# A change to a kernel

A Trainium2 kernel in raw Bass. Each change is traced through the code before it is run; then its result is given, and at the end why.

## The inputs

From the reference program:

~~~python
kernel_name = 'mk_seq_preln_d1_jaxref_r8_d3fe8d'
_drawn_inputs = setup_inputs
def setup_inputs(seed: int=0):
    np.random.seed(seed)
    _w = jnp.asarray
    def _L0_attn_setup():
        import jax, jax.numpy as jnp
        import numpy as np
        H = 8
        LN_EPS = 1e-05
        key = jax.random.key(seed)
        ks = jax.random.split(key, 4)
        B, S, D = (4, 256, 128)
        x = jax.random.normal(ks[0], (B, S, D), dtype=jnp.float32)
        sc = 1.0 / np.sqrt(D)
        Wq = jax.random.normal(ks[1], (D, D), dtype=jnp.float32) * sc
        Wk = jax.random.normal(ks[2], (D, D), dtype=jnp.float32) * sc
        Wv = jax.random.normal(ks[3], (D, D * H), dtype=jnp.float32) * sc
        return {'x': x, 'Wq': Wq, 'bq': jnp.zeros((D,), jnp.float32), 'Wk': Wk, 'bk': jnp.zeros((D,), jnp.float32), 'Wv': Wv, 'bv': jnp.zeros((D * H,), jnp.float32), 'gamma': jnp.ones((D,), jnp.float32), 'beta': jnp.zeros((D,), jnp.float32)}
    _L0_attn_in = _L0_attn_setup()
    def _L0_ffn_setup():
        import jax, jax.numpy as jnp
        import numpy as np
        NUM_EXPERTS = 8
        TOP_K = 2
        D_MODEL = 128
        D_HID = 512
        BATCH, SEQ = (2, 256)
        key = jax.random.key(seed)
        ks = jax.random.split(key, 5)
        s = 0.02
        return {'x': jax.random.normal(ks[0], (BATCH, SEQ, D_MODEL), dtype=jnp.float32), 'Wg': jax.random.normal(ks[1], (D_MODEL, NUM_EXPERTS), dtype=jnp.float32) * s, 'bg': jnp.zeros((NUM_EXPERTS,), dtype=jnp.float32), 'W0': jax.random.normal(ks[2], (NUM_EXPERTS, D_MODEL, D_HID), dtype=jnp.float32) * s, 'b0': jnp.zeros((NUM_EXPERTS, D_HID), dtype=jnp.float32), 'W1': jax.random.normal(ks[3], (NUM_EXPERTS, D_MODEL, D_HID), dtype=jnp.float32) * s, 'b1': jnp.zeros((NUM_EXPERTS, D_HID), dtype=jnp.float32), 'W2': jax.random.normal(ks[4], (NUM_EXPERTS, D_HID, D_MODEL), dtype=jnp.float32) * s, 'b2': jnp.zeros((NUM_EXPERTS, D_MODEL), dtype=jnp.float32)}
    _L0_ffn_in = _L0_ffn_setup()
    _d = {'L0_attn_x': _L0_attn_in['x'], 'L0_attn_Wq': _L0_attn_in['Wq'], 'L0_attn_bq': _L0_attn_in['bq'], 'L0_attn_Wk': _L0_attn_in['Wk'], 'L0_attn_bk': _L0_attn_in['bk'], 'L0_attn_Wv': _L0_attn_in['Wv'], 'L0_attn_bv': _L0_attn_in['bv'], 'L0_attn_gamma': _L0_attn_in['gamma'], 'L0_attn_beta': _L0_attn_in['beta'], 'L0_ffn_Wg': _L0_ffn_in['Wg'], 'L0_ffn_bg': _L0_ffn_in['bg'], 'L0_ffn_W0': _L0_ffn_in['W0'], 'L0_ffn_b0': _L0_ffn_in['b0'], 'L0_ffn_W1': _L0_ffn_in['W1'], 'L0_ffn_b1': _L0_ffn_in['b1'], 'L0_ffn_W2': _L0_ffn_in['W2'], 'L0_ffn_b2': _L0_ffn_in['b2']}
    _x0 = _d['L0_attn_x']
    _d['L0_attn_x'] = jax.random.normal(jax.random.fold_in(jax.random.key(seed), 1), (2, 2048, 128), dtype=_x0.dtype)
    del _x0
    return _d
def setup_inputs(seed=0):
    import zlib
    import numpy as np
    out = dict(_drawn_inputs(seed))
    spreads = {'L0_attn_bq': (0.0, 0.1),
     'L0_attn_bk': (0.0, 2.0),
     'L0_attn_bv': (0.0, 0.1),
     'L0_attn_gamma': (1.0, 0.2),
     'L0_attn_beta': (0.0, 0.1),
     'L0_ffn_bg': (0.0, 0.1),
     'L0_ffn_b0': (0.0, 0.8),
     'L0_ffn_b1': (0.0, 0.8),
     'L0_ffn_b2': (0.0, 0.493)}
    factors = {'L0_ffn_W0': 6.904, 'L0_ffn_W1': 6.964, 'L0_ffn_W2': 6.312}
    for name, (base, spread) in spreads.items():
        noise = np.random.default_rng([zlib.crc32(name.encode()), seed]).standard_normal(out[name].shape)
        drawn = base * np.exp(spread * noise) if base else spread * noise
        out[name] = jnp.asarray(drawn.astype(out[name].dtype))
    for name, factor in factors.items():
        out[name] = (out[name] * factor).astype(out[name].dtype)
    return out
~~~

## The kernel

This version passes the check below. Parts that the changes do not touch are left out, as marked.

~~~python
from contextlib import ExitStack
import concourse.bass as bass
from concourse import mybir
ALU = mybir.AluOpType
ACT = mybir.ActivationFunctionType
AX = mybir.AxisListType
F32 = mybir.dt.float32
F32R = mybir.dt.float32r
BF16 = mybir.dt.bfloat16
P = 128
BATCH, SEQ, D = 2, 2048, 128
HEADS, DK = 8, 16
EXPERTS, HID = 8, 512
EPS = 1e-5
TOKENS = BATCH * SEQ
TILES = TOKENS // P
GROUPS = TILES // 4
NHEADS = BATCH * HEADS
PAIRS = NHEADS // 2
KEYB = SEQ // P
# ... lines 21 to 23 left out
VW = 32
# ... lines 25 to 28 left out
HC = HID // P
FT = EXPERTS * HC
PER_TILE = STEPS // FT
FIRST = 40
TILES_BESIDE = (STEPS - FIRST) // PER_TILE
STACK_SEM = 16 * 2 * 3
MROW_SEM = 16 * 3 * 4
def wait(eng, sem, n):
    if isinstance(n, tuple):
        base, more, level = n
        if more:
            eng.reg_add(level, base, more)
        eng.wait_ge(sem, level if more else base)
    elif n > 0:
        eng.wait_ge(sem, n)
# ... lines 44 to 67 left out
def in_groups(step, g):
    if 0 <= g < GROUPS:
        step(g)
def load_stack(sp, parts_d, q, k, par, head, landed):
    for part, row, times in ((0, 0, 3), (1, 3 * DK, 2), (2, 5 * DK, 1)):
        end = row + DK * times
        sp.dma_start(q[row:end, par, :], parts_d[0, head, part:part + 1].to_broadcast([times, DK, SEQ])
                     ).then_inc(landed[par], 16)
        sp.dma_start(k[row:end, par, :], parts_d[1, head, 0:times]).then_inc(landed[par], 16)
def load_values(sp, values_d, values, par, head, landed):
    sp.dma_start(values[:, par].rearrange("p k v -> p (k v)"),
                 values_d.rearrange("b h p v -> (b h) p v")[head]).then_inc(landed[par], 16)
def setup_stage(nc, io, scratch, keep, stacks):
    (x, Wq, bq, Wk, bk, Wv, bv, gamma, beta, Wg, bg, b0, b1, b2) = io
    parts_d, values_d = scratch
    (ident, rank, bg_b, wg_hl, b0_c, b1_c, b1h_c, b2_sb, sel, comb3, exponent) = keep
    (q_max, k_max, q_exp, k_exp, values, max_landed, exp_landed, values_landed) = stacks
    with ExitStack() as ctx:
        def sb(name, shape, dt=F32):
            return ctx.enter_context(nc.sbuf_tensor(name, shape, dt))
        def sem(name):
            return ctx.enter_context(nc.semaphore(name))
# ... lines 90 to 99 left out
        b_rows = sb("b_rows", [FT, 2, P])
# ... lines 101 to 104 left out
        part = [[sb(f"part{w}{i}", [P, BATCH, SEQ], BF16) for i in range(3)] for w in "qk"]
        qf, kf = sb("qf", [P, 2, 512]), sb("kf", [P, 2, 512])
        qr, kr = sb("qr", [P, 2, 512]), sb("kr", [P, 2, 512])
        vh = sb("vh", [P, BATCH, HEADS, KEYB, VW])
        ps_t, ps_q, ps_k, ps_v = [
            [ctx.enter_context(nc.psum_tensor(f"ps_{n}{i}", [P, 512], F32)) for i in range(2)]
            for n in "tqkv"]
        x_landed = [sem(f"x_landed{g}") for g in range(GROUPS)]
# ... lines 113 to 117 left out
        qf_done, q1_done, qr_done, q2_done, q3_done = [sem(f"{n}_done") for n in ("qf", "q1", "qr", "q2", "q3")]
        kf_done, k1_done, kr_done, k2_done, k3_done = [sem(f"{n}_done") for n in ("kf", "k1", "kr", "k2", "k3")]
        v_done, vh_zero, vh_one, ident_zero, ident_done, const_zero, const_done = [
            sem(n) for n in ("v_done", "vh_zero", "vh_one", "ident_zero", "ident_done", "const_zero", "const_done")]
        wgh_done, wgl_done, b_cols, b1h_done = [
            sem(n) for n in ("wgh_done", "wgl_done", "b_cols", "b1h_done")]
        parts_written, values_written = [[sem(f"{n}_written{b}") for b in range(BATCH)] for n in ("parts", "values")]
        x_t = x.rearrange("b (n p) d -> p (b n) d", p=P)
        def col(v):
            return v.rearrange("(p a) -> p a", a=1)
        with nc.Block() as block:
            @block.sync
# ... lines 130 to 157 stand in the diff
                nc.gpsimd.memset(ident[:], 0.0).then_inc(ident_zero, 1)
                pool.wait_ge(ident_zero, 1)
                nc.gpsimd.affine_select(out=ident[:], in_=ident[:], compare_op=ALU.not_equal, fill=1.0, base=0,
                                        pattern=[[-1, P]], channel_multiplier=1).then_inc(ident_done, 1)
                nc.gpsimd.memset(exponent[:], -0.5).then_inc(const_done, 1)
                nc.gpsimd.memset(vh[:, :, :, :, DK + 1:VW], 0.0).then_inc(vh_one, 1)
                nc.gpsimd.memset(vh[:, :, :, :, DK:DK + 1], 1.0).then_inc(vh_one, 1)
# ... lines 165 to 169 left out
                def key_rest(g):
                    b, c = g // 4, 512 * (g % 4)
                    pool.wait_ge(k1_done, g + 1)
                    nc.gpsimd.tensor_tensor(kr[:, g % 2, :], kf[:, g % 2, :], part[1][0][:, b, c:c + 512],
                                            ALU.subtract).then_inc(kr_done, 1)
                def key_part3(g):
                    b, c = g // 4, 512 * (g % 4)
                    pool.wait_ge(k2_done, g + 1)
                    nc.gpsimd.tensor_tensor(part[1][2][:, b, c:c + 512], kr[:, g % 2, :],
                                            part[1][1][:, b, c:c + 512], ALU.subtract).then_inc(k3_done, 1)
# ... lines 180 to 190 left out
                for i in range(-3, GROUPS + 1):
# ... lines 192 to 197 left out
            def _(act):
# ... lines 199 to 220 left out
                def first_parts(g):
                    b, c = g // 4, 512 * (g % 4)
                    act.wait_ge(qf_done, g + 1)
                    nc.scalar.activation(part[0][0][:, b, c:c + 512], qf[:, g % 2, :], ACT.Copy).then_inc(q1_done, 1)
                    act.wait_ge(kf_done, g + 1)
                    nc.scalar.activation(part[1][0][:, b, c:c + 512], kf[:, g % 2, :], ACT.Copy).then_inc(k1_done, 1)
                def second_parts(g):
                    b, c = g // 4, 512 * (g % 4)
                    act.wait_ge(qr_done, g + 1)
                    nc.scalar.activation(part[0][1][:, b, c:c + 512], qr[:, g % 2, :], ACT.Copy).then_inc(q2_done, 1)
                    act.wait_ge(kr_done, g + 1)
                    nc.scalar.activation(part[1][1][:, b, c:c + 512], kr[:, g % 2, :], ACT.Copy).then_inc(k2_done, 1)
                for i in range(-3, GROUPS + 1):
# ... lines 234 to 238 left out
                nc.scalar.activation(b0_c[:], ps_t[0][:, 0:FT], ACT.Copy)
                nc.scalar.activation(b1_c[:], ps_t[0][:, FT:2 * FT], ACT.Copy)
                nc.scalar.mul(b1h_c[:], ps_t[0][:, FT:2 * FT], 0.5).then_inc(b1h_done, 1)
            @block.vector
            def _(dve):
                nc.vector.memset(k_exp[ROWS:ROWS + 3, :, :], 1.0)
                def moments(g):
# ... lines 246 to 254 left out
                    nc.vector.tensor_scalar(ve[:, 4 * g:4 * g + 4], mv[:, 4 * g:4 * g + 4, 1], 1.0 + EPS, EPS * EPS,
                                            ALU.mult, ALU.add).then_inc(ve_done, 1)
                def normalise(g):
                    dve.wait_ge(rstd_done, g + 1)
                    for j in range(4 * g, 4 * g + 4):
                        last = nc.vector.tensor_scalar(xs[:, j, :], xs[:, j, :], mv[:, j, 0:1], rstd[:, j:j + 1],
                                                       ALU.subtract, ALU.mult)
                    last.then_inc(xhat_done, 1)
                def query_out(g):
                    dve.wait_ge(q_ps, g + 1)
                    if g >= 2:
                        dve.wait_ge(q1_done, g - 1)
                        dve.wait_ge(qr_done, g - 1)
                    nc.vector.tensor_scalar(qf[:, g % 2, :], ps_q[g % 2][:], bq_c[:], float(DK) ** -0.5,
                                            ALU.add, ALU.mult).then_inc(qf_done, 1)
                def values_out(g):
                    dve.wait_ge(v_ps, g + 1)
                    for j in range(4):
                        last = nc.vector.tensor_tensor(
                            vh[:, g // 4, :, 4 * (g % 4) + j, 0:DK],
                            ps_v[g % 2][:, D * j:D * j + D].rearrange("p (h v) -> p h v", v=DK),
                            bv_sum[:].rearrange("p (h v) -> p h v", v=DK), ALU.add)
                    last.then_inc(v_done, 1)
                def query_rest(g):
                    b, c = g // 4, 512 * (g % 4)
                    dve.wait_ge(q1_done, g + 1)
                    if g >= 2:
                        dve.wait_ge(q2_done, g - 1)
                        dve.wait_ge(q3_done, g - 1)
                    nc.vector.tensor_tensor(qr[:, g % 2, :], qf[:, g % 2, :], part[0][0][:, b, c:c + 512],
                                            ALU.subtract).then_inc(qr_done, 1)
                def query_part3(g):
                    b, c = g // 4, 512 * (g % 4)
                    dve.wait_ge(q2_done, g + 1)
                    dve.wait_ge(qr_done, g + 1)
                    nc.vector.tensor_tensor(part[0][2][:, b, c:c + 512], qr[:, g % 2, :],
                                            part[0][1][:, b, c:c + 512], ALU.subtract).then_inc(q3_done, 1)
                for i in range(-3, GROUPS + 1):
# ... lines 293 to 314 left out
            def _(pe):
# ... lines 316 to 323 left out
                def projections(g):
# ... lines 325 to 336 left out
                    if g >= 2:
                        pe.wait_ge(v_done, g - 1)
# ... lines 339 to 343 left out
                for i in range(-3, GROUPS + 1):
# ... lines 345 to 347 left out
                for i in range(2):
                    last = nc.tensor.transpose(ps_t[0][:, FT * i:FT * i + FT], b_rows[:, i, :], ident[0:FT, 0:FT])
                last.then_inc(b_cols, 1)
def main_stage(nc, x, weights, out, scratch, keep, stacks):
    parts_d, values_d = scratch
    (ident, rank, bg_b, wg_hl, b0_c, b1_c, b1h_c, b2_sb, sel, comb3, exponent) = keep
    (q_max, k_max, q_exp, k_exp, values, max_landed, exp_landed, values_landed) = stacks
    W0, W1, W2 = weights
    with ExitStack() as ctx:
        def sb(name, shape, dt=F32):
            return ctx.enter_context(nc.sbuf_tensor(name, shape, dt))
        def sem(name):
            return ctx.enter_context(nc.semaphore(name))
# ... lines 361 to 379 left out
        next_h, next_l = sb("next_h", [P, 512], F32R), sb("next_l", [P, 512], F32R)
# ... lines 381 to 388 left out
        comb_b = sb("comb_b", [P, 2, 512])
        hid, gate = sb("hid", [P, 4, 512]), sb("gate", [P, 2, 512])
        hid_h, hid_l = sb("hid_h", [P, 2, 512], F32R), sb("hid_l", [P, 2, 512], F32R)
        y_sum, y_scaled = w_raw[:, 0, :], w_raw[:, 1, :]
# ... lines 393 to 395 left out
        ps_o, ps_g, ps_u, ps_y = [ctx.enter_context(nc.psum_tensor(n, [P, 512], F32))
                                  for n in ("ps_o", "ps_g", "ps_u", "ps_y")]
# ... lines 398 to 400 left out
            sem(n) for n in ("fold_done", "fold_t", "neg_done", "m1_done", "negr_done", "m2_done", "m_ready")]
        score_ps, probs_done, pv_done, o_done = sem("score_ps"), sem("probs_done"), sem("pv_done"), sem("o_done")
        w_landed = [sem(f"w_landed{i}") for i in range(2)]
        wh_done, w_done = sem("wh_done"), sem("w_done")
        names = ("xin_landed o_turned den_done att_done xres_done st_done mv_done ve_done rs_done xhat_done xt_ps h_moved l_moved "
                 "xth_done xtl_done logit_ps lsum_done logit_done top1_done hit1_done pick1_done rank1_done sel1_done "
                 "rest_done top2_done hit2_done pick2_done rank2_done sel2_done gap_done gexp_done gsum_done "
                 "gate1_done gate2_done mix1_done mix2_done comb_done comb_ps comb_t_done comb1_done comb_r_done "
                 "comb2_done comb3_done b2_ps y_init bcast_ps bcast_done gate_ps up_ps gate_done "
                 "silu_done hid_done hi_done lo_done y_ps y_scaled_done y_done final_ps base_done out_done").split()
        S = {n: sem("e_" + n) for n in names}
        out_stored = sem("out_stored")
        x_pairs = x.rearrange("b s d -> (b s) d").rearrange("(f h c q) d -> f h q c d", h=2, c=4, q=64)
        out_pairs = out.rearrange("b s d -> (b s) d").rearrange("(f h c q) d -> f h q c d", h=2, c=4, q=64)
        def alone(f, back, n=0):
            return isinstance(f.p, int) and (f.p - back, n) >= (PAIRS - 2, TILES_BESIDE)
        def expert_summed(f, t, back):
            e = (t - FIRST - 23) // 16
            late = 2 if alone(f, back, 4 * e + 4) else 0
            return e if 0 <= e < EXPERTS and (t - FIRST - 23 - late) % 16 == 0 else None
        def down_tile(f, t, back):
            late = alone(f, back, (t - FIRST) // PER_TILE)
            m, rest = divmod(t - FIRST - 10 - 2 * late, PER_TILE)
            done = late and f.p - back == PAIRS - 2 and m < TILES_BESIDE - 2
            return m if 0 <= m < FT and rest == 0 and not done else None
        def gate_bank(f, back, n):
            return ps_m[0] if alone(f, back, n) and n % 2 else ps_g
        def up_bank(f, back, n):
            return ps_m[1] if alone(f, back, n) and n % 2 else ps_u
# ... lines 430 to 433 left out
        def other_bank(f):
            return ps_s[0] if isinstance(f.p, int) and f.p >= PAIRS else ps_u
        other_readers = {PAIRS: {5: ("bcast_done", 54), 9: ("att_done", 15), 17: ("att_done", 16),
                                 21: ("bcast_done", 55), 25: ("xtl_done", 8), 33: ("lsum_done", 8),
                                 37: ("bcast_done", 56), 49: ("comb_t_done", 8), 53: ("bcast_done", 57),
                                 57: ("out_done", 7), 65: ("y_init", 8), 81: ("bcast_done", 58),
                                 97: ("bcast_done", 59), 113: ("bcast_done", 60)},
                         PAIRS + 1: {1: ("bcast_done", 61), 17: ("bcast_done", 62), 33: ("bcast_done", 63),
                                     53: ("bcast_done", 64)}}
        block = ctx.enter_context(nc.Block())
        @block.sync
        def _(sp):
            def load_for_max(pair, h):
                wait(sp, max_ps, pair(STEPS, HSTEPS * (h - 1)))
                load_stack(sp, parts_d, q_max, k_max, h % 2, pair.number(2, h), max_landed)
            def load_for_exp(pair, h):
                wait(sp, score_ps, pair(STEPS, HSTEPS * (h - 1)))
                load_stack(sp, parts_d, q_exp, k_exp, h % 2, pair.number(2, h), exp_landed)
                wait(sp, pv_done, pair(2 * KEYB, KEYB * (h - 1)))
                load_values(sp, values_d, values, h % 2, pair.number(2, h), values_landed)
            def load_m_rows(pair, h):
                wait(sp, m_ready, pair(2, h + 1))
                for i in range(3):
                    row = q_exp[ROWS + i:ROWS + i + 1, h % 2, :].rearrange("a (c q s) -> a q c s", q=4, s=32)
                    for q in range(4):
                        sp.dma_start(row[:, q], m_parts[32 * q:32 * q + KEYB, h % 2, i, :]
                                     ).then_inc(mrow_landed[h % 2], 16)
            def body(pair, attention, experts, tail):
                if experts:
                    wait(sp, S["b2_ps"], pair(1, -1))
                    for h in range(2):
                        sp.dma_start(x_in[64 * h:64 * h + 64], x_pairs[pair.number(1, -1), h]
                                     ).then_inc(S["xin_landed"], 16)
                last = isinstance(pair.p, int) and pair.p == PAIRS - 1
                if attention:
                    if not last:
                        load_for_max(pair, 2)
                    load_for_exp(pair, 1)
                    load_m_rows(pair, 1)
                if tail:
                    wait(sp, S["out_done"], pair(1, -1))
                    for h in range(2):
                        sp.dma_start(out_pairs[pair.number(1, -2), h], out_sb[64 * h:64 * h + 64]
                                     ).then_inc(out_stored, 16)
                if attention:
                    if not last:
                        load_for_max(pair, 3)
# ... lines 481 to 486 stand in the diff
        @block.tensor
        def _(pe):
            def max_block(pair, s):
                head, par = s // HSTEPS, s // HSTEPS % 2
                c, j = s % HSTEPS // QC, s % QC
                if s % HSTEPS == 0:
                    wait(pe, max_landed[par], pair(STACK_SEM, STACK_SEM * (head // 2 + 1)))
                wait(pe, max_done, pair(STEPS, s - (3 if beside_nothing(pair) else 1)))
                nc.tensor.matmul(max_bank(pair, s)[:], q_max[0:ROWS, par, P * c:P * c + P],
                                 k_max[0:ROWS, par, 512 * j:512 * j + 512], start=True,
                                 stop=True).then_inc(max_ps, 1)
            def score_block(pair, s):
                par, t, j = s // HSTEPS, s % HSTEPS // QC, s % QC
                if s % HSTEPS == 0:
                    wait(pe, exp_landed[par], pair(STACK_SEM, STACK_SEM))
                    wait(pe, mrow_landed[par], pair(MROW_SEM, MROW_SEM))
                wait(pe, probs_done, pair(STEPS, s - 1))
                nc.tensor.matmul(ps_s[s % 2][:], k_exp[0:ROWS + 3, par, P * t:P * t + P],
                                 q_exp[0:ROWS + 3, par, 512 * j:512 * j + 512], start=True,
                                 stop=True).then_inc(score_ps, 1)
            def value_products(pair, k):
                par, t = k // KEYB % 2, k % KEYB
                if t == 0:
                    wait(pe, values_landed[par], pair(16, 16))
                    wait(pe, o_done, pair(2, k // KEYB))
                wait(pe, probs_done, pair(STEPS, QC * k + QC))
                for j in range(QC):
                    last = nc.tensor.matmul(ps_o[VW * j:VW * j + VW, :], values[:, par, t, :],
                                            probs[:, k % 2, j, :], start=(t == 0), stop=(t == KEYB - 1),
                                            tile_position=(0, VW * j))
# ... lines 517 to 521 left out
            def tile_products(f, t, back):
                def at(each, more):
                    return f(each, more - back * each)
                n, kind = (t - FIRST) // PER_TILE, (t - FIRST) % PER_TILE
                if 0 <= n < FT and kind == 1:
                    e, c = n // HC, P * (n % HC)
                    if n == 0:
                        wait(pe, S["h_moved"], at(1, 1))
# ... lines 530 to 532 left out
                    second = alone(f, back, n - 1)
                    wait(pe, S["gate_done"], at(FT, n - second))
                    product(gate_bank(f, back, n)[:], w_h[1][:, e, c:c + P], w_l[1][:, e, c:c + P], xt_h[:], xt_l[:],
                            True, True).then_inc(S["gate_ps"], 1)
                if 0 <= n < FT and kind == 3:
                    e, c = n // HC, P * (n % HC)
                    reader = {3: ("out_done", at(1, 0)), 4: ("y_init", at(1, 1))}
                    reader.update({HC * i + 2: ("bcast_done", at(EXPERTS, i + 1)) for i in range(EXPERTS)})
                    if alone(f, back, n):
                        reader = {}
                    else:
                        reader.update({(STEPS + step - FIRST) // PER_TILE: user for step, user in (
                            (5, ("att_done", at(2, 3))), (9, ("att_done", at(2, 4))), (21, ("xtl_done", at(1, 2))),
                            (25, ("lsum_done", at(1, 2))), (37, ("comb_t_done", at(1, 2))))})
                    if n in reader:
                        wait(pe, S[reader[n][0]], reader[n][1])
                    wait(pe, S["hid_done"], at(FT, n - alone(f, back, n - 1)))
                    product(up_bank(f, back, n)[:], w_h[0][:, e, c:c + P], w_l[0][:, e, c:c + P], xt_h[:], xt_l[:],
                            True, True).then_inc(S["up_ps"], 1)
                m = down_tile(f, t, back)
                if m is not None:
# ... lines 554 to 560 stand in the diff
            def other_products(f, t, back):
                def at(each, more):
                    return f(each, more - back * each)
                ps = other_bank(f)
                def bank_is_free():
                    if ps is ps_u:
                        wait(pe, S["hid_done"], at(FT, (t - FIRST) // PER_TILE))
# ... lines 568 to 582 left out
                if t == 21:
# ... lines 584 to 587 left out
                    last.then_inc(S["xt_ps"], 1)
                if t == 25:
                    bank_is_free()
                    wait(pe, S["xth_done"], at(1, 1))
                    wait(pe, S["xtl_done"], at(1, 1))
                    for c in range(4):
                        for i, a in enumerate((next_h, next_l)):
# ... lines 595 to 604 left out
                e = (t - FIRST - 9) // 16
                if 0 <= e < EXPERTS and (t - FIRST) % 16 == 9:
# ... lines 607 to 610 left out
                if t == FIRST + 17:
                    bank_is_free()
                    nc.tensor.matmul(ps[:], b2_sb[:], comb_t, start=True, stop=True).then_inc(S["b2_ps"], 1)
                if t == FIRST + 13 + STEPS:
                    bank_is_free()
                    wait(pe, S["y_done"], at(EXPERTS, EXPERTS))
                    for c in range(4):
                        last = nc.tensor.transpose(ps[:, P * c:P * c + P], y_sum[:, P * c:P * c + P], ident[:])
                    last.then_inc(S["final_ps"], 1)
            def body(pair, attention, experts, tail):
                if isinstance(pair.p, int) and pair.p == PAIRS:
                    wait(pe, max_done, STEPS * PAIRS)
                for s in range(STEPS):
# ... lines 624 to 627 left out
                    late = s - 1 if beside_nothing(pair) else s
                    if late % QC == 0 and (late > 0 and attention or late == 0 and experts):
                        value_products(pair, late // QC - 1)
                    for step in (tile_products, other_products):
                        if tail:
                            step(pair, s + STEPS, 2)
                        if experts:
# ... lines 635 to 639 left out
        def _(act):
# ... lines 641 to 644 left out
                    wait(act, pv_done, pair(2 * KEYB, k - 1))
                nc.scalar.activation(probs[:, k % 2, j, :], ps_s[s % 2][:], ACT.Exp).then_inc(probs_done, 1)
            def copy_sums(pair, h):
                wait(act, pv_done, pair(2 * KEYB, KEYB * (h + 1)))
                wait(act, S["o_turned"], pair(2, 0 if h == 0 else -2))
                nc.scalar.activation(o_sb[:, h % 2, :], ps_o[:], ACT.Copy).then_inc(o_done, 1)
# ... lines 651 to 666 stand in the diff
                    wait(act, S["y_scaled_done"], at(EXPERTS, e - 1))
                    nc.scalar.activation(comb_b[:, e % 2, :], other_bank(f)[:], ACT.Copy, scale=0.5
                                         ).then_inc(S["bcast_done"], 1)
                if t == FIRST:
                    wait(act, S["up_ps"], at(FT, 0))
                    wait(act, S["xtl_done"], at(1, 1))
                    nc.scalar.activation(xt_l[:], next_l[:], ACT.Copy).then_inc(S["l_moved"], 1)
                if t == FIRST + 18:
                    wait(act, S["b2_ps"], at(1, 1))
                    act.wait_ge(w_done, 3 * EXPERTS)
                    nc.scalar.activation(y_sum, other_bank(f)[:], ACT.Copy).then_inc(S["y_init"], 1)
            def after_exponential(f, t, back):
                def at(each, more):
                    return f(each, more - back * each)
                n, kind = (t - FIRST) // PER_TILE, (t - FIRST) % PER_TILE
                if 0 <= n < FT and kind == 3:
                    wait(act, S["silu_done"], at(FT, n - 1))
                    nc.scalar.activation(gate[:, n % 2, :], gate_bank(f, back, n)[:], ACT.Identity, bias=b1_c[:, n:n + 1]
                                         ).then_inc(S["gate_done"], 1)
                n -= 1
                if 0 <= n < FT and kind == 1 and not alone(f, back, n + 1):
                    wait(act, S["hid_done"], at(FT, n + 1))
                    wait(act, S["y_ps"], at(FT, n - 1))
                    nc.scalar.activation(hid_h[:, n % 2, :], hid[:, n % 4, :], ACT.Copy).then_inc(S["hi_done"], 1)
                if t == 31:
                    wait(act, S["gap_done"], at(1, 1))
                    nc.scalar.activation(gap_exp[:], gap[:], ACT.Exp).then_inc(S["gexp_done"], 1)
                if t == 100:
                    wait(act, S["xres_done"], at(1, 1))
                    wait(act, out_stored, at(32, 0))
# ... lines 697 to 706 stand in the diff
                        after_exponential(pair, s + STEPS, 2)
                    if experts:
                        after_exponential(pair, s, 1)
                    if s == 0 and experts:
                        copy_sums(pair, -1)
                    if s == HSTEPS + beside_nothing(pair) and attention:
# ... lines 713 to 715 left out
        def _(dve):
# ... lines 717 to 724 left out
            def row_maxima(pair, head, step):
# ... lines 726 to 734 left out
                if step == 2:
                    wait(dve, fold_t, pair(2, head + 1))
                    wait(dve, negr_done, pair(2, head))
                    nc.vector.tensor_scalar(negmax[:], rowmax_t[:], -1.0, None, ALU.mult).then_inc(neg_done, 1)
# ... lines 739 to 756 left out
            def expert_steps(f, t, back):
                def at(each, more):
                    return f(each, more - back * each)
# ... lines 760 to 774 left out
                if t in (18, 19):
                    after("rs_done")
                    for c in (0, 1) if t == 18 else (2, 3):
                        ts(x_hat[:, c, :], x_res[:, c, :], mv[:, c, 0:1], rstd[:, c:c + 1],
                           ALU.subtract, ALU.mult).then_inc(S["xhat_done"], 1)
                if t == 22:
                    after("xth_done")
                    after("l_moved", 1, 0)
                    tt(next_l[:], other_bank(f)[:], next_h[:].bitcast(F32), ALU.subtract).then_inc(S["xtl_done"], 1)
# ... lines 784 to 793 left out
                if t == 29:
                    after("sel1_done")
                    vec.scalar_tensor_tensor(out=rest[:], in0=hit1[:], scalar=-3.0e38, in1=logits[:],
                                             op0=ALU.mult, op1=ALU.add).then_inc(S["rest_done"], 1)
# ... lines 798 to 807 left out
                if t == 34:
                    after("gate2_done")
                    after("sel2_done")
                    tt(sel2[:], hit2[:], per_tile(gate2), ALU.mult).then_inc(S["mix2_done"], 1)
# ... lines 812 to 823 left out
            def before_max(f, t, back):
                def at(each, more):
                    return f(each, more - back * each)
# ... lines 827 to 830 left out
                if t == FIRST:
                    after("up_ps", FT, 0)
                    after("xth_done")
                    vec.tensor_copy(xt_h[:], next_h[:]).then_inc(S["h_moved"], 1)
                n, kind = (t - FIRST) // PER_TILE - 1, (t - FIRST) % PER_TILE
                if 0 <= n < FT and kind == 0:
                    after("gate_done", FT, n + 1)
                    vec.scalar_tensor_tensor(out=hid[:, n % 4, :], in0=hid[:, n % 4, :], scalar=1.0,
                                             in1=gate[:, n % 2, :], op0=ALU.add, op1=ALU.mult
                                             ).then_inc(S["silu_done"], 1)
                    after("up_ps", FT, n + 1)
                    after("silu_done", FT, n + 1)
                    vec.scalar_tensor_tensor(out=hid[:, n % 4, :], in0=up_bank(f, back, n)[:], scalar=b0_c[:, n:n + 1],
                                             in1=hid[:, n % 4, :], op0=ALU.add, op1=ALU.mult
                                             ).then_inc(S["hid_done"], 1)
                if 0 <= n < FT and kind == 0 and alone(f, back, n + 1):
                    after("hid_done", FT, n + 1)
                    after("y_ps", FT, n - 1)
                    vec.tensor_copy(hid_h[:, n % 2, :], hid[:, n % 4, :]).then_inc(S["hi_done"], 1)
                if t in (6, 10):
                    half = (t - 6) // 4
                    after("o_turned", 2, half + 1)
                    sums = other_bank(f)[:].rearrange("p (a c j) -> p a c j", a=4, j=VW)
                    vec.reciprocal(inv_den[:, 4 * half:4 * half + 4, :], sums[:, :, :, DK]).then_inc(S["den_done"], 1)
                    after("den_done", 2, half + 1)
                    dst = x_hat[:].rearrange("p c (a j) -> p a c j", j=DK)
                    for a in range(4):
                        inv = inv_den[:, 4 * half + a, :].unsqueeze(2).to_broadcast([P, 4, DK])
# ... lines 859 to 865 stand in the diff
                    tt(y_scaled, ps_y[:], comb_b[:, e % 2, :], ALU.mult).then_inc(S["y_scaled_done"], 1)
                if t == 26:
                    after("logit_ps")
                    vec.tensor_reduce(logits[:], other_bank(f)[:, 0:8 * EXPERTS].rearrange("p (c w e) -> p c e w", c=4, w=2),
                                      AX.X, ALU.add).then_inc(S["lsum_done"], 1)
                if t == 27:
                    after("logit_done")
                    vec.tensor_reduce(top1[:], logits[:], AX.X, ALU.max).then_inc(S["top1_done"], 1)
                if t == 28:
                    after("hit1_done")
                    tt(sel1[:], hit1[:], rank[:], ALU.mult).then_inc(S["pick1_done"], 1)
# ... lines 877 to 882 left out
                if t == 31:
                    after("hit2_done")
                    tt(sel2[:], hit2[:], rank[:], ALU.mult).then_inc(S["pick2_done"], 1)
# ... lines 886 to 891 left out
                if t == 34:
                    after("gate1_done")
                    tt(gate2[:], gate1[:], gap_exp[:], ALU.mult).then_inc(S["gate2_done"], 1)
                    tt(sel1[:], hit1[:], per_tile(gate1), ALU.mult).then_inc(S["mix1_done"], 1)
# ... lines 896 to 899 left out
                if t == 38:
                    after("comb_ps")
                    vec.tensor_copy(comb_t, other_bank(f)[0:EXPERTS, :]).then_inc(S["comb_t_done"], 1)
                if t == FIRST + 14 + STEPS:
                    after("final_ps")
                    after("base_done")
                    tt(out_sb[:], other_bank(f)[:].rearrange("p (c d) -> p c d", c=4), out_sb[:],
                       ALU.add).then_inc(S["out_done"], 1)
# ... lines 908 to 912 left out
            def body(pair, attention, experts, tail):
                for s in range(STEPS):
                    if experts:
# ... lines 916 to 918 left out
                    if experts and s == 15:
# ... lines 920 to 925 left out
                    if tail:
                        expert_steps(pair, s + STEPS, 2)
                    if experts:
                        expert_steps(pair, s, 1)
# ... lines 930 to 938 left out
        def _(pool):
            def expert_steps(f, t, back):
                def at(each, more):
                    return f(each, more - back * each)
                if t == 11:
                    wait(pool, S["att_done"], at(2, 2))
                    wait(pool, S["base_done"], at(1, 0))
                    wait(pool, S["xin_landed"], at(32, 32))
                    nc.gpsimd.tensor_tensor(x_res[:], x_hat[:], x_in[:], ALU.add).then_inc(S["xres_done"], 1)
                if t == 16:
                    wait(pool, S["ve_done"], at(1, 1))
                    nc.gpsimd.tensor_tensor(rstd[:], ve[:], exponent[:, 0:4], ALU.pow).then_inc(S["rs_done"], 1)
                if t == 42:
                    wait(pool, S["comb1_done"], at(1, 1))
                    nc.gpsimd.tensor_tensor(comb_r[:], comb_t, comb3[0:EXPERTS, :], ALU.subtract
                                            ).then_inc(S["comb_r_done"], 1)
                n = (t - FIRST) // PER_TILE - 1
                if 0 <= n < FT and (t - FIRST) % PER_TILE == 1:
                    wait(pool, S["hi_done"], at(FT, n + 1))
                    nc.gpsimd.tensor_tensor(hid_l[:, n % 2, :], hid[:, n % 4, :], hid_h[:, n % 2, :].bitcast(F32),
# ... lines 959 to 964 stand in the diff
                        wait(pool, S["y_init"], at(1, 1))
                    nc.gpsimd.tensor_tensor(y_sum, y_sum, y_scaled, ALU.add).then_inc(S["y_done"], 1)
            def body(pair, attention, experts, tail):
                for s in range(STEPS):
                    if tail:
                        expert_steps(pair, s + STEPS, 2)
                    if experts:
                        expert_steps(pair, s, 1)
            def load(i):
                w, e = i // EXPERTS, i % EXPERTS
                if i >= 2:
                    pool.wait_ge(w_done, i - 1)
                src = (W0[e], W1[e], W2[e].rearrange("(c p) d -> p c d", p=P))[w]
                dst = w_raw[:, i % 2, :]
                if w == 2:
                    dst = dst.rearrange("p (c d) -> p c d", c=HC)
                pool.dma_start(dst, src).then_inc(w_landed[i % 2], 16)
            load(0)
            for i in range(3 * EXPERTS):
# ... lines 984 to 987 left out
                nc.gpsimd.tensor_scalar(w_h[w][:, e, :], w_raw[:, i % 2, :], 1.0, 0.0, ALU.mult,
# ... lines 989 to 993 left out
def block_kernel(nc, x, Wq, bq, Wk, bk, Wv, bv, gamma, beta, Wg, bg, W0, b0, W1, b1, W2, b2, out):
    parts_d = nc.dram_tensor("parts_scratch", [2, NHEADS, 3, DK, SEQ], BF16).ap()
    values_d = nc.dram_tensor("values_scratch", [BATCH, HEADS, P, KEYB * VW], F32).ap()
    with ExitStack() as ctx:
        def sb(name, shape, dt=F32):
            return ctx.enter_context(nc.sbuf_tensor(name, shape, dt))
        keep = (sb("ident", [P, P]), sb("rank", [P, 4, EXPERTS]), sb("bg_b", [P, EXPERTS]),
                sb("wg_hl", [P, 2, EXPERTS], F32R),
                sb("b0_c", [P, FT]), sb("b1_c", [P, FT]), sb("b1h_c", [P, FT]),
                sb("b2_sb", [EXPERTS, D]), sb("sel", [96, EXPERTS, P], BF16), sb("comb3", [96, 512], BF16),
                sb("exponent", [P, 4]))
        stacks = (sb("q_max", [P, 2, SEQ], BF16), sb("k_max", [P, 2, SEQ], BF16),
                  sb("q_exp", [P, 2, SEQ], BF16), sb("k_exp", [P, 2, SEQ], BF16),
                  sb("values", [P, 2, KEYB, VW]),
                  *[[ctx.enter_context(nc.semaphore(f"{name}_landed{i}")) for i in range(2)]
                    for name in ("max", "exp", "values")])
        setup_stage(nc, (x, Wq, bq, Wk, bk, Wv, bv, gamma, beta, Wg, bg, b0, b1, b2), (parts_d, values_d), keep,
                    stacks)
        main_stage(nc, x, (W0, W1, W2), out, (parts_d, values_d), keep, stacks)
# ... lines 1013 to 1015 left out
def kernel(**inputs):
# ... lines 1017 to 1026 left out
    out = nc.dram_tensor("out_dram", (BATCH, SEQ, D), F32, kind="ExternalOutput").ap()
# ... lines 1028 to 1030 left out
~~~

## The check

Each version is built for the chip and then run in the instruction-level simulator with its race detector on. The run must end, and the outputs must be finite and agree with the reference within bounds. A version can fail by a data race, a semaphore race, a deadlock, NaN or inf, wrong values, a read of memory that it has not written, or a refusal by the build. The simulator fills memory that was never written with NaN and refuses most reads of bytes that still belong to an earlier tile.

## Change 1, to the kernel above

~~~diff
--- before.py
+++ after.py
@@ -130,28 +130,26 @@
             def _(sp):
                 for g in range(GROUPS):
                     sp.dma_start(xs[:, 4 * g:4 * g + 4, :], x_t[:, 4 * g:4 * g + 4, :]).then_inc(x_landed[g], 16)
-                for g in range(GROUPS):
-                    b, c = g // 4, 512 * (g % 4)
+                for b in range(BATCH):
                     heads = slice(HEADS * b, HEADS * b + HEADS)
-                    for i, (sq, sk) in enumerate(((q1_done, k1_done), (q2_done, k2_done), (q3_done, k3_done))):
-                        for w, done in ((0, sq), (1, sk)):
-                            sp.wait_ge(done, g + 1)
-                            sp.dma_start(parts_d[w, heads, i, :, c:c + 512], part[w][i][:, b, c:c + 512]
-                                         ).then_inc(parts_written[b], 16)
-                    if g % 4 == 3:
-                        if b == 0:
-                            sp.wait_ge(parts_written[0], 16 * 6 * 4)
+                    for first, groups in ((0, 2), (2, 1), (3, 1)):
+                        done = 4 * b + first + groups
+                        cols = slice(512 * first, 512 * (first + groups))
+                        for i, (sq, sk) in enumerate(((q1_done, k1_done), (q2_done, k2_done), (q3_done, k3_done))):
+                            for w, part_done in ((0, sq), (1, sk)):
+                                sp.wait_ge(part_done, done)
+                                sp.dma_start(parts_d[w, heads, i, :, cols], part[w][i][:, b, cols]
+                                             ).then_inc(parts_written[b], 16)
+                        if b == 0 and first == 3:
+                            sp.wait_ge(parts_written[0], 16 * 6 * 3)
                             load_stack(sp, parts_d, q_max, k_max, 0, 0, max_landed)
-                            load_stack(sp, parts_d, q_exp, k_exp, 0, 0, exp_landed)
-                            load_stack(sp, parts_d, q_max, k_max, 1, 1, max_landed)
-                    sp.wait_ge(v_done, g + 1)
-                    k = 4 * (g % 4)
-                    sp.dma_start(values_d[b].rearrange("h p (k v) -> p h k v", v=VW)[:, :, k:k + 4, :],
-                                 vh[:, b, :, k:k + 4, :]).then_inc(values_written[b], 16)
-                sp.wait_ge(values_written[0], 16 * 4)
-                load_values(sp, values_d, values, 0, 0, values_landed)
-                sp.wait_ge(parts_written[1], 16 * 6 * 4)
-                sp.wait_ge(values_written[1], 16 * 4)
+                        sp.wait_ge(v_done, done)
+                        keys = slice(4 * first, 4 * (first + groups))
+                        sp.dma_start(values_d[b].rearrange("h p (k v) -> p h k v", v=VW)[:, :, keys, :],
+                                     vh[:, b, :, keys, :]).then_inc(values_written[b], 16)
+                sp.wait_ge(values_written[0], 16 * 3)
+                sp.wait_ge(parts_written[1], 16 * 6 * 3)
+                sp.wait_ge(values_written[1], 16 * 3)
                 sp.wait_ge(keep_landed, 16 * 4)
             @block.gpsimd
             def _(pool):
@@ -481,6 +479,8 @@
                         load_for_exp(pair, 2)
                         load_m_rows(pair, 2)
             start = Pair(sp, 0)
+            load_for_exp(start, 0)
+            load_for_max(start, 1)
             load_m_rows(start, 0)
             over_pairs(sp, body)
             sp.wait_ge(out_stored, 32 * PAIRS)
@@ -554,7 +554,6 @@
                     e, c = m // HC, m % HC
                     if c == 0:
                         wait(pe, S["y_scaled_done"], at(EXPERTS, e))
-                    wait(pe, S["hi_done"], at(FT, m + 1))
                     wait(pe, S["lo_done"], at(FT, m + 1))
                     product(ps_y[:], w_h[2][:, e, P * c:P * c + P], w_l[2][:, e, P * c:P * c + P],
                             hid_h[:, m % 2, :], hid_l[:, m % 2, :], c == 0, c == HC - 1).then_inc(S["y_ps"], 1)
@@ -651,16 +650,16 @@
             def before_exponential(f, t, back):
                 def at(each, more):
                     return f(each, more - back * each)
+                if t == 22:
+                    wait(act, S["xt_ps"], at(1, 1))
+                    wait(act, S["h_moved"], at(1, 0))
+                    nc.scalar.activation(next_h[:], other_bank(f)[:], ACT.Copy).then_inc(S["xth_done"], 1)
                 n, kind = (t - FIRST) // PER_TILE, (t - FIRST) % PER_TILE
                 if 0 <= n < FT and kind == 2:
                     wait(act, S["gate_ps"], at(FT, n + 1))
                     wait(act, S["lo_done"], at(FT, n - 3))
                     nc.scalar.activation(hid[:, n % 4, :], gate_bank(f, back, n)[:], ACT.Tanh, bias=b1h_c[:, n:n + 1],
                                          scale=0.5)
-                if t == 22:
-                    wait(act, S["xt_ps"], at(1, 1))
-                    wait(act, S["h_moved"], at(1, 0))
-                    nc.scalar.activation(next_h[:], other_bank(f)[:], ACT.Copy).then_inc(S["xth_done"], 1)
                 e = (t - FIRST - 10) // 16
                 if 0 <= e < EXPERTS and (t - FIRST) % 16 == 10:
                     wait(act, S["bcast_ps"], at(EXPERTS, e + 1))
@@ -697,10 +696,10 @@
                     nc.scalar.activation(out_sb[:], x_res[:], ACT.Copy).then_inc(S["base_done"], 1)
             def body(pair, attention, experts, tail):
                 for s in range(STEPS):
+                    if experts:
+                        before_exponential(pair, s, 1)
                     if tail:
                         before_exponential(pair, s + STEPS, 2)
-                    if experts:
-                        before_exponential(pair, s, 1)
                     if attention:
                         exponentials(pair, s)
                     if tail:
@@ -859,7 +858,7 @@
                         last = tt(dst[:, 4 * half + a], sums[:, a, :, 0:DK], inv, ALU.mult)
                     last.then_inc(S["att_done"], 1)
                 e = expert_summed(f, t, back)
-                if e is not None:
+                if e is not None and alone(f, back, HC * (e + 1)):
                     after("y_ps", FT, HC * (e + 1))
                     after("bcast_done", EXPERTS, e + 1)
                     after("y_done", EXPERTS, e)
@@ -959,6 +958,12 @@
                                             ALU.subtract).then_inc(S["lo_done"], 1)
                 e = expert_summed(f, t, back)
                 if e is not None:
+                    if not alone(f, back, HC * (e + 1)):
+                        wait(pool, S["y_ps"], at(FT, HC * (e + 1)))
+                        wait(pool, S["bcast_done"], at(EXPERTS, e + 1))
+                        wait(pool, S["y_done"], at(EXPERTS, e))
+                        nc.gpsimd.tensor_tensor(y_scaled, ps_y[:], comb_b[:, e % 2, :], ALU.mult
+                                                ).then_inc(S["y_scaled_done"], 1)
                     wait(pool, S["y_scaled_done"], at(EXPERTS, e + 1))
                     wait(pool, S["y_done"], at(EXPERTS, e))
                     if e == 0:
~~~

### Trace

1. Hunks in order.
 - Setup `sync`: the stores of `part` and `vh` go out in groups of columns (2, 1, 1) per batch. It touches `parts_written`, `values_written`, `parts_d` and `values_d`, and drops the early loads of `q_exp`/`k_exp` head 0, the max stack of head 1, and `values` head 0.
 - Main `sync` prologue: adds `load_for_exp(start, 0)` and `load_for_max(start, 1)`.
 - Tensor: drops the wait on `S["hi_done"]` before the down product.
 - Scalar `before_exponential`: the `t == 22` copy to `next_h` moves ahead of the Tanh.
 - Scalar `body`: the `experts` call moves ahead of the `tail` call.
 - Vector: the `y_scaled` product is now issued only where `alone(...)` holds.
 - Pool: where `alone` does not hold, Pool issues the `y_scaled` product, reading `ps_y` and `comb_b`, and increments `S["y_scaled_done"]`.

2. Setup stores. Per batch, `first, groups` is (0,2), (2,1), (3,1). For b = 0, `done` is 2, 3, 4; for b = 1 it is 6, 7, 8. Columns are 0:1024, 1024:1536, 1536:2048, covering SEQ once. Does `sp.wait_ge(part_done, done)` cover the widest chunk? Group g increments each part semaphore once, so `done` = 2 means groups 0 and 1 are complete: covered.

3. Store counts. Six DMAs per chunk and three chunks give 18 × 16 = 288, equal to `16 * 6 * 3`. Values: three DMAs, 48, equal to `16 * 3`. All increments of the semaphore are demanded, so full landing is shown. Key slices are 0:8, 8:12, 12:16, matching `KEYB` = 16. `vh` zeros and ones: `v_done` alone does not order the memsets of columns 16 to 31. Some order must come from the left-out lines, as `vh_zero` and `vh_one` are not awaited in the printed sync code before or after the change. The hunk removes no such wait.

4. Moved loads. The dropped setup loads were exp stack 0, max stack 1 and values 0. `load_for_exp(start, 0)` calls `load_stack(... q_exp, k_exp, 0, ...)` and `load_values(... 0 ...)`, with head from `pair.number(2, 0)`. `load_for_max(start, 1)` fills parity 1. Their waits are `pair(STEPS, HSTEPS * (h - 1))`: for h = 0 a negative number, for h = 1 zero. If `Pair(sp, 0)` returns plain integers, as the `n > 0` test in `wait` suggests, they pass at once; the class is left out. DRAM contents: the setup ended with waits for `parts_written[1]` and both `values_written`, and `parts_written[0]` was awaited at `first == 3`. Increments per head are unchanged, 96 for stacks and 16 for values, so `STACK_SEM` still fits.

5. Is `k_exp[ROWS:ROWS + 3]` set to ones before use, and does the later stack load overwrite it? `load_stack` writes rows 0 to 96 only, and the memset starts at ROWS, whose definition is left out; nothing here changes the rows written.

6. The dropped `hi_done` wait. Pool's subtraction for tile m has `wait(pool, S["hi_done"], at(FT, n + 1))` before it and increments `lo_done` on completion. So `lo_done` ≥ m + 1 implies that `hid_h` of tile m was written. Order is carried through the chain.

7. Scalar reordering. With QC = 4 and KEYB = 16, HSTEPS is 64 and STEPS is 128, and PER_TILE is 4. At s = 22 the tail has t = 150, kind 2, n = 27. Now the `next_h` copy waits for `xt_ps` before Tanh 27. Can `xt_ps` depend on Tanh 27? At t = 21 the bank wait is `at(FT, (21 - 40) // 4)`, thus hid of tiles 0 to 26 of the tail. Tile 26's `hid_done` is at tail t = 148, s = 20, whose Tanh was issued at s = 18. No cycle. At s = 40 the experts copy to `xt_l` waits for `up_ps` of tile 31, issued at t = 167, s = 39; the tail at t = 168 has n = 32, so nothing lies behind it. Tail broadcast copies fall at s = 2, 18, 34, where the experts call only adds something at 22, 40 and later, so no clash arises there.

8. The moved `y_scaled` product. Conditions: Vector issues when `alone(f, back, HC * (e + 1))`, Pool when it does not, so each e gets one producer. Semaphore values are the same: `y_ps` 4(e+1), `bcast_done` e+1, `y_done` e. Order closes: Pool waits on its own `y_scaled_done` before the sum.

9. Operands of that new instruction: `nc.gpsimd.tensor_tensor(y_scaled, ps_y[:], comb_b[:, e % 2, :], ALU.mult)`. `y_scaled` is `w_raw[:, 1, :]`, SBUF. `comb_b` is SBUF. `ps_y` comes from `nc.psum_tensor(n, [P, 512], F32)`, so it is PSUM. The Trainium skill's "PSUM — Partial Sum Buffer" page states that GpSimd has no PSUM port and that any GpSimd operation with a PSUM operand fails the back end's verifier. Previously the read of `ps_y` was on Vector, which may read one PSUM tensor.

10. Is the illegal branch ever emitted? `alone` first needs `isinstance(f.p, int)`, then a pair within the last two. For the first experts pair (f.p = 1, back 1: 0, below PAIRS - 2 = 6), or a looped pair whose p is not an int, `alone` is false. `expert_summed` returns e = 0 at t = 63, so the Pool instruction is emitted for each expert of the ordinary pairs. The branch cannot be skipped.

11. Weighing. The waits, counts and reorderings close on the printed lines, apart from left-out ones. The Pool read of `ps_y` is certain and is met at the build, ahead of any simulation. The forecast is that the build refuses the kernel because a GpSimd instruction has a PSUM operand.

Verdict before the run: the build refuses it (chance of passing: 2 in 100).

### Result

The version was refused by the build.

~~~text
ValueError: I-11604 (InstTensorTensor): ins[0], tensor 'ps_y', is in PSUM, which the Pool engine (nc.gpsimd) cannot read or write, and the compiler refuses it. Issue this instruction on nc.vector or nc.scalar, or give it a tensor in SBUF
  line 998, in _: over_pairs(pool, body)
  line 56, in over_pairs: body(Pair(eng, 1), True, True, False)
  line 977, in body: expert_steps(pair, s, 1)
  line 965, in expert_steps: nc.gpsimd.tensor_tensor(y_scaled, ps_y[:], comb_b[:, e % 2, :], ALU.mult
~~~

## Trying a fix

Step 9 found it: `ins[0]`, `ps_y`, is in PSUM and `nc.gpsimd.tensor_tensor` cannot read it; `Pair(eng, 1)` is step 10's first ordinary pair. The repair gives every expert's product back to Vector, which needs no SBUF copy or semaphore. No other printed `nc.gpsimd` operand is in PSUM.

~~~diff
--- before.py
+++ after.py
@@ -859,5 +859,5 @@
                     last.then_inc(S["att_done"], 1)
                 e = expert_summed(f, t, back)
-                if e is not None and alone(f, back, HC * (e + 1)):
+                if e is not None:
                     after("y_ps", FT, HC * (e + 1))
                     after("bcast_done", EXPERTS, e + 1)
@@ -959,10 +959,4 @@
                 e = expert_summed(f, t, back)
                 if e is not None:
-                    if not alone(f, back, HC * (e + 1)):
-                        wait(pool, S["y_ps"], at(FT, HC * (e + 1)))
-                        wait(pool, S["bcast_done"], at(EXPERTS, e + 1))
-                        wait(pool, S["y_done"], at(EXPERTS, e))
-                        nc.gpsimd.tensor_tensor(y_scaled, ps_y[:], comb_b[:, e % 2, :], ALU.mult
-                                                ).then_inc(S["y_scaled_done"], 1)
                     wait(pool, S["y_scaled_done"], at(EXPERTS, e + 1))
                     wait(pool, S["y_done"], at(EXPERTS, e))
~~~

Vector again issues one product per expert and increments `y_scaled_done` once, while Pool keeps only the sum over SBUF operands, so the refusal goes. The refusal hid the rest of the change from simulation: 288 and 48 as store counts, the moved loads, `lo_done` standing for `hi_done`, and Scalar's new order at s = 22 and 40. These close on the printed lines; the left-out `Pair` class and loop code are the remaining risk. Chance of passing: 88 in 100.

The patched version passed the check.

The run confirms that the build accepts the kernel and that the check passes once Vector issues all the products; no chip ran the patched version. The patch cures the fault. It gives up the move of the ordinary pairs' `y_scaled` product to Pool, so that part of the change is taken back. The store grouping, the moved loads, the dropped wait and the Scalar order passed together; no run tested any of them alone.

## Why change 1 failed

The rule is that GpSimd has no way into PSUM, for a read or a write. It stands in the Trainium skill's "PSUM — Partial Sum Buffer" page, and the build enforces it. Before the change these lines were protected because the product was on Vector, which may take one tensor input from PSUM, and Pool did only the sum of `y_sum` and `y_scaled`, both parts of `w_raw` in SBUF.

On a chip. The build refuses this version, so no program exists and nothing reaches a chip.

The trace in hindsight. The forecast was right. Steps 9 and 10 decided it, and the traceback confirms step 10's pair.

One small false figure, in step 5: "rows 0 to 96 only". The slices end at 48, 80 and 96, so rows 0 to 95 are written; the step's conclusion does not depend on it. Step 4 gives one form for all the waits of the moved loads; `load_for_exp` also waits on `pv_done` for `pair(2 * KEYB, KEYB * (h - 1))`, which is negative too at h = 0.

Step 3 (the `vh` memsets), step 4 (the `Pair` class), step 5 (`ROWS`) and step 7 (`QC` and the bank wait at `t == 21`) rest on left-out lines. The refusal settled none of the orderings in steps 2 to 8. The patched version keeps the hunks of steps 2 to 7 unchanged and passed, so the check found no fault in them together. The split of step 8 between Vector and Pool is gone from it, so its ordering was never run.

To carry over. When a change moves an instruction to `nc.gpsimd`, or adds one there, look up where each operand was allocated: one PSUM operand is enough for the build to refuse it. Then confirm that the instruction is emitted at least once.
